# A change to a kernel

A Trainium2 kernel in Tile. Each change is traced through the code before it is run; then its result is given, and at the end why.

## The inputs

From the reference program:

~~~python
kernel_name = 'mk_prb_d2_jaxref_r8_4bf721'
~~~

The reference program's inputs, by name, type and shape:

~~~text
L0_attn_x: float32 [2, 1024, 512]
L0_attn_Wqkv: float32 [512, 384]
L0_attn_bqkv: float32 [384]
L0_attn_Wo: float32 [128, 512]
L0_attn_bo: float32 [512]
L0_ffn_W_res: float32 [16, 512]
L0_ffn_W_pre: float32 [4, 512]
L0_ffn_W_post: float32 [4, 512]
L0_ffn_H_res_base: float32 [4, 4]
L0_ffn_H_pre_base: float32 [4]
L0_ffn_H_post_base: float32 [4]
L0_ffn_gate: float32 [1]
L0_ffn_W_branch: float32 [128, 128]
L1_attn_Wq: float32 [4096, 512]
L1_attn_Wk_down: float32 [256, 512]
L1_attn_Wv_down: float32 [256, 512]
L1_attn_Wk_up: float32 [1024, 256]
L1_attn_Wv_up: float32 [1024, 256]
L1_attn_Wo: float32 [512, 4096]
L1_ffn_weight: float32 [512, 512]
L1_ffn_lora_A: float32 [8, 512, 16]
L1_ffn_lora_B: float32 [8, 16, 512]
L1_ffn_gw1: float32 [32, 512]
L1_ffn_gb1: float32 [32]
L1_ffn_ln_gamma: float32 [32]
L1_ffn_ln_beta: float32 [32]
L1_ffn_gw2: float32 [8, 32]
L1_ffn_gb2: float32 [8]
~~~

## The kernel

This version passes the check below.

~~~python
import itertools
import math
from contextlib import ExitStack
import concourse.bass as bass
import concourse.tile as tile
from concourse import mybir
from concourse._compat import with_exitstack
F16 = mybir.dt.float16
F32 = mybir.dt.float32
AF = mybir.ActivationFunctionType
ALU = mybir.AluOpType
AX = mybir.AxisListType
PSUM = bass.MemoryType.PSUM
P = 128
S = 1024
NB = 2
NT = S // P
H = 512
NC = H // P
NH = 32
NG = 8
NEG = -1e+30
CAPACITY = 768.0
LN_EPS = 1e-5
RMS_EPS = 1.1920929e-07
FB, PB, LB, XB, WB = 4, 3, 3, 4, 9
QR = 32
NR = P // QR
LG = ((0, 1, 2, 3), (4, 5, 6, 7))
MP = (1, 3, 6, 7)
NP = (3, 0, 3, 0, 0, 2, 0, 2)
LP = ((0, 1, 2, 4, 5, 6, 7), (0, 1, 2, 4, 5, 6))
F0 = (((0, 1, 2, 3), (4, 5, 6, 7)), (range(0, 8),))
FP = ((0, 2, 0, 2, 0, 2, 0, 2), (2, 2, 2, 2, 2, 2, 2, 2))
X1 = 7
CA, CB, CC, CD = 4, 1, 1, 3
SK0, SKN, MX0, MXN, LN1 = 1, 116, 122, 74, 198
G0, G1, GL, WT, LX, LA = 16, 200, 3, 220, 231, 240
AVD, WOD = 5, 10
KVN, QN, QNN, QH = 19, 18, 24, 1
FW, FF = 210, 221
BS, BP, BV = 4, 3, 1
CQ, CV = (0, 1), (0, 0)
PSCALE = 16384.0
@with_exitstack
def tile_model(ctx: ExitStack, tc: tile.TileContext, out: bass.AP, a: dict):
    nc = tc.nc
    V, A, G = nc.vector, nc.scalar, nc.gpsimd
    const = ctx.enter_context(tc.tile_pool(name="const", bufs=1))
    sb = ctx.enter_context(tc.tile_pool(name="sb", bufs=2))
    ps = ctx.enter_context(tc.tile_pool(name="ps", bufs=2, space=PSUM))
    count = [0]
    def T(tag, shape, dt=F32, bufs=None):
        count[0] += 1
        kw = {} if bufs is None else {"bufs": bufs}
        return sb.tile(shape, dt, tag=tag, name=f"{tag}_{count[0]}", **kw)
    def C(name, shape, dt=F32):
        return const.tile(shape, dt, tag=name, name=name)
    def PP(shape=(P, 512)):
        count[0] += 1
        return ps.tile(list(shape), F32, tag="pp", name=f"pp_{count[0]}", bufs=BP)
    def bc(ap, axis, n):
        return ap.unsqueeze(axis).to_broadcast(
            [*ap.shape[:axis], n, *ap.shape[axis:]])
    PASSES = ((0, 0), (0, 1), (1, 0))
    def mm3(dst, pairs):
        n = len(pairs)
        for i, (lhs, rhs) in enumerate(pairs):
            for j, (l, r) in enumerate(PASSES):
                nc.tensor.matmul(dst, lhs(l), rhs(r),
                                 start=(i == 0 and j == 0),
                                 stop=(i == n - 1 and j == 2))
    def split_pool(stage, hl_hi, hl_lo, scale):
        first = G.tensor_scalar(stage, stage, scale, 1.0, ALU.mult, ALU.mult)
        G.tensor_scalar(hl_hi, stage, 1.0, 1.0, ALU.mult, ALU.mult)
        G.tensor_tensor(hl_lo, stage, hl_hi, ALU.subtract)
        return first
    def split_dve(src, hl_hi, hl_lo, scale):
        V.tensor_scalar(hl_hi, src, scale, None, ALU.mult)
        V.scalar_tensor_tensor(hl_lo, src, scale, hl_hi, ALU.mult, ALU.subtract)
    def evac(src, hl_hi, hl_lo, scale):
        A.activation(hl_hi, src, AF.Copy, scale=scale)
        return V.scalar_tensor_tensor(hl_lo, src, scale, hl_hi, ALU.mult, ALU.subtract)
    A.preload_act_table_set("natural_log_exp_and_others")
    mask = C("mask", [P, 512], mybir.dt.bfloat16)
    G.memset(mask, 0.0)
    for h in range(NR):
        mh = mask[h * QR:(h + 1) * QR, 512 - QR:512]
        G.affine_select(mh, mh, [[-1, QR]], ALU.is_ge, NEG, base=0, channel_multiplier=1)
    ones = C("ones", [P, P], F16)
    G.memset(ones, 1.0)
    pm = C("pm", [P, 8])
    for e in range(8):
        G.memset(pm[:, e:e + 1], 8.0 - e)
    acc = {}
    def load_x(b):
        for t in range(NT):
            acc[b, t] = C(f"acc{b}_{t}", [P, H])
            nc.sync.dma_start(acc[b, t], a["x"][(b * NT + t) * P:(b * NT + t + 1) * P, :])
    load_x(0)
    w0 = T("cmp", [P, NC * 2 * S], F16, bufs=1)
    cut = [0]
    def part0(*shape):
        n = math.prod(shape)
        v = w0[:, cut[0]:cut[0] + n]
        cut[0] += n
        return v
    wqk0 = part0(NC, 2, 256).rearrange("p (c l n) -> p c l n", c=NC, l=2)
    wv0 = part0(NC, 2, 152).rearrange("p (c l n) -> p c l n", c=NC, l=2)
    wb0 = part0(2, P).rearrange("p (l n) -> p l n", l=2)
    wo0 = T("wo", [P, 2, H], F16, bufs=WB)
    st_v = T("P", [P, NC, 152], bufs=PB)
    nc.sync.dma_start(st_v.rearrange("p c n -> p (c n)"), a["Wvr"])
    consts = C("consts", [P, 385])
    nc.sync.dma_start(consts, a["consts"].partition_broadcast(P))
    base24, gate, gb1 = consts[:, 0:24], consts[:, 24:25], consts[:, 25:57]
    gam, bet, gb2 = consts[:, 57:89], consts[:, 89:121], consts[:, 121:129]
    gw2 = consts[:, 129:385]
    st_qk = T("P", [P, NC, 256], bufs=PB)
    nc.sync.dma_start(st_qk.rearrange("p c n -> p (c n)"), a["Wqk"])
    bqkv = C("bqkv", [P, 3])
    nc.sync.dma_start(bqkv, a["bqkv"])
    st_o = T("P", [P, 5 * P], bufs=PB)
    nc.sync.dma_start(st_o, a["Wbo"])
    bo_st = T("Q", [1, H], bufs=2)
    nc.sync.dma_start(bo_st, a["bo"].unsqueeze(0))
    bo = T("wo", [1, 2, H], F16, bufs=WB)
    row = C("row", [1, P], F16)
    G.memset(row, 32.0)
    gs = C("gs", [P, 2])
    def split_w0a():
        evac(st_v[:, :, 128:152], wv0[:, :, 0, 128:152], wv0[:, :, 1, 128:152], 256.0)
        evac(st_v[:, :, 0:128], wv0[:, :, 0, 0:128], wv0[:, :, 1, 0:128], 8.0)
    def split_w0b():
        evac(st_qk, wqk0[:, :, 0, :], wqk0[:, :, 1, :], 8.0)
        A.activation(bqkv, bqkv, AF.Copy, scale=32.0)
        split_pool(st_o[:, 0:P], wb0[:, 0], wb0[:, 1], 32.0)
        split_pool(st_o[:, P:], wo0[:, 0], wo0[:, 1], 32.0)
        split_pool(bo_st, bo[:, 0], bo[:, 1], 32.0)
        A.activation(gs[:, 1:2], gate, AF.Exp, scale=-1.0)
        V.tensor_scalar(gs[:, 0:1], gs[:, 1:2], 1.0, 4.0, ALU.add, ALU.mult)
        V.reciprocal(gs[:, 0:1], gs[:, 0:1])
        V.tensor_tensor(gs[:, 1:2], gs[:, 1:2], gs[:, 0:1], ALU.mult)
    last_pool, last_row, last_T = [None], [None], [None]
    last_hi, last_lo, last_low = [None], [None], [None]
    def after(*insts):
        st = ExitStack()
        for i in insts:
            st.enter_context(tc.issue_after(i.ins))
        return st
    def behind(i, j, wait=False):
        kind = mybir.DependencyClass.Sync if wait else mybir.DependencyClass.NoSync
        tc.add_manual_dep(i.ins, j.ins.name, mybir.DependencyInfo(
            kind, mybir.DependencyReason.DATA), reason="behind")
    def rsqrt(y, ve, tag):
        t = T(tag, list(ve.shape), bufs=2)
        A.activation(t, ve, AF.Ln)
        A.activation(y, t, AF.Exp, scale=-0.5)
        V.tensor_tensor(t, y, y, ALU.mult)
        V.tensor_tensor(t, t, ve, ALU.mult)
        V.tensor_scalar(t, t, -0.5, 1.5, ALU.mult, ALU.add)
        V.tensor_tensor(y, y, t, ALU.mult)
    def layernorm(b, tag):
        mv = C(f"mv{tag}{b}", [P, NT, 2])
        rs = C(f"rs{tag}{b}", [P, 3, NT])
        return mv, rs
    def layernorm_tiles(b, mv, rs, ts):
        ve = T("ve", [P, NT], bufs=2)
        sl = slice(ts[0], ts[-1] + 1)
        for t in ts:
            st = T("bnst", [P, 6], bufs=2)
            V.bn_stats(st, acc[b, t])
            V.bn_aggr(mv[:, t, :], st)
        V.tensor_scalar(ve[:, sl], mv[:, sl, 1], LN_EPS, None, ALU.add)
        rsqrt(rs[:, 0, sl], ve[:, sl], "rs")
        V.tensor_scalar(rs[:, 2, sl], rs[:, 0, sl], 4.0, None, ALU.mult)
        return V.scalar_tensor_tensor(rs[:, 1, sl], mv[:, sl, 0], -1.0, rs[:, 2, sl],
                                      ALU.mult, ALU.mult)
    def normed_T(b, mv, rs, t, dst, pool, tags=(("f2k", FB), ("wo", WB))):
        xn = T(tags[0][0], [P, NC, P], bufs=tags[0][1])
        xf = xn.rearrange("p c d -> p (c d)")
        hl = T(tags[1][0], [P, NC, 2, P], F16, bufs=tags[1][1])
        if pool > 1:
            A.activation(xf, acc[b, t], AF.Identity, scale=rs[:, 2, t:t + 1], bias=rs[:, 1, t:t + 1])
        elif pool:
            G.tensor_scalar(xf, acc[b, t], rs[:, 2, t:t + 1], rs[:, 1, t:t + 1], ALU.mult, ALU.add)
        else:
            V.tensor_scalar(xf, acc[b, t], rs[:, 2, t:t + 1], rs[:, 1, t:t + 1], ALU.mult, ALU.add)
        last_hi[0] = A.activation(hl[:, :, 0, :], xn, AF.Copy)
        eng = G if pool in (1, 2) else V
        lo = eng.tensor_tensor(hl[:, :, 1, :], xn, hl[:, :, 0, :], ALU.subtract)
        (last_pool if eng is G else last_lo)[0] = lo
        last_T[0] = nc.sync.dma_start_transpose(dst, hl.rearrange("p c l d -> p (c l d)"))
    def proj_T(w, xT, half):
        p = PP()
        sl = slice(4 * half, 4 * half + 4)
        mm3(p, [(lambda l, c=c: w(c, l), lambda r, c=c: xT[:, sl, 2 * c + r, :])
                for c in range(NC)])
        return p
    def srow():
        count[0] += 1
        return ps.tile([P, 512], F32, tag="s", name=f"s_{count[0]}", bufs=BS)
    def rows_scores(q, K, W):
        pieces = [(0, W)] if W <= 512 else [(0, W // 2), (W // 2, W // 2)]
        got = []
        for o, w in pieces:
            pt = srow()
            mm3(pt[:, :w], [(q, lambda r: K[:, r, o:o + w])])
            got.append((o, w, pt))
        return got
    def share(got, n, k, make):
        if k % n == 0:
            got[0] = make()
        return got[0][:, k % n]
    P_of, hl_of = [None], [None]
    def rows_exp(pieces, causal, scale, n, k):
        W = pieces[-1][0] + pieces[-1][1]
        Pm = share(P_of, n, k, lambda: T("P", [P, n, S // n], bufs=PB))
        nm = T("nm", [P, 2], bufs=4)
        last = None
        for k, (o, w, pt) in enumerate(pieces):
            first = 1.0e30 if last is None else last
            if causal and o + w == W:
                last_row[0] = V.tensor_tensor_reduce(Pm[:, o:o + w], pt[:, :w], mask[:, 512 - w:],
                                       -scale, first, ALU.add, ALU.min,
                                       nm[:, k:k + 1])
            else:
                last_row[0] = V.tensor_scalar(Pm[:, o:o + w], pt[:, :w], -scale, first,
                                ALU.mult, ALU.min, accum_out=nm[:, k:k + 1])
            last = nm[:, k:k + 1]
        r = T("r", [P, 2], bufs=4)
        A.activation(Pm[:, :W], Pm[:, :W], AF.Exp, bias=last, scale=-1.0,
                     accum_out=r[:, 0:1])
        return Pm, r, W
    def rows_parts(W, n, k):
        m = -(-W // P)
        hl = share(hl_of, n, k, lambda: T("Phl", [P, n, 2 * S // n], F16, bufs=LB))
        return hl[:, :2 * m * P].rearrange("p (l k) -> p l k", l=2)
    def rows_hi(Pm, r, W, pool, hl):
        V.reciprocal(r[:, 1:2], r[:, 0:1])
        A.activation(r[:, 1:2], r[:, 1:2], AF.Copy, scale=PSCALE)
        if pool:
            A.activation(Pm[:, :W], Pm[:, :W], AF.Copy, scale=r[:, 1:2])
            A.activation(hl[:, 0, :W], Pm[:, :W], AF.Copy)
        else:
            A.activation(hl[:, 0, :W], Pm[:, :W], AF.Copy, scale=r[:, 1:2])
    def rows_lo(Pm, r, W, pool, hl, dst):
        if pool:
            G.tensor_tensor(hl[:, 1, :W], Pm[:, :W], hl[:, 0, :W], ALU.subtract)
        else:
            lo = V.scalar_tensor_tensor(hl[:, 1, :W], Pm[:, :W], r[:, 1:2], hl[:, 0, :W],
                                        ALU.mult, ALU.subtract)
            last_low[0] = lo
        if W < hl.shape[2]:
            behind(G.memset(hl[:, :, W:], 0.0), lo)
        nc.sync.dma_start_transpose(dst, hl.rearrange("p l k -> p (l k)"))
    pending = []
    def row_step(q=None, K=None, W=None, causal=None, scale=None, dst=None, pool=None, n=1, k=0):
        if q is not None:
            pieces = rows_scores(q, K, W)
        old = None
        if pending:
            old = pending.pop()
            rows_hi(*old[:5])
        if q is not None:
            pending.append((*rows_exp(pieces, causal, scale, n, k), pool, rows_parts(W, n, k), dst))
        if old:
            rows_lo(*old)
    def out_tile():
        count[0] += 1
        return ps.tile([P, 512], F32, tag="av", name=f"av_{count[0]}", bufs=BV)
    def attn_out(p, Vh, PT, nj):
        for j in range(nj):
            for k, (l, r) in enumerate(PASSES):
                nc.tensor.matmul(p, Vh(j, l), PT(r * nj + j),
                                 start=(j == 0 and k == 0),
                                 stop=(j == nj - 1 and k == 2))
    SC0 = 1.0 / (math.sqrt(128.0) * 1024.0)
    logit, Hm, sk = {}, {}, {}
    def front0(b, between=lambda: None):
        mv, rs = layernorm(b, "a")
        xT = T("xT", [P, NT, 2 * NC, P], F16, bufs=1)
        for ts in F0[b]:
            layernorm_tiles(b, mv, rs, ts)
            for t in ts:
                if b == 0:
                    tags = ("wq", 4), ("wo", WB)
                    normed_T(b, mv, rs, t, xT[:, t], FP[b][t], tags)
                    if t == X1:
                        with tc.issue_after(last_T[0].ins):
                            load_x(1)
                else:
                    normed_T(b, mv, rs, t, xT[:, t], FP[b][t])
                    between()
            if b == 0 and ts[0] == 0:
                split_w0a()
        lead = [x[0] for x in (last_pool, last_hi, last_lo)]
        ms = T("rms", [P, NT], bufs=2)
        V.tensor_tensor(ms, rs[:, 0], rs[:, 0], ALU.mult)
        V.tensor_tensor(ms, ms, mv[:, :, 1], ALU.mult)
        V.tensor_scalar(ms, ms, RMS_EPS, None, ALU.add)
        rf = T("rf", [P, NT], bufs=2)
        rsqrt(rf, ms, "rs")
        V.tensor_scalar(rf, rf, 1.0 / 1024.0, None, ALU.mult)
        lg = T("lg", [P, NT, 24], bufs=1)
        Vh = T("V", [P, NT, 2, P], F16, bufs=2)
        for t in range(NT):
            p = PP() if t % 2 or b else srow()
            mm3(p[:, :152], [(lambda l, c=c: xT[:, t, 2 * c + l, :],
                              lambda r, c=c: wv0[:, c, r, :]) for c in range(NC)])
            V.scalar_tensor_tensor(lg[:, t, :], p[:, 128:152], rf[:, t:t + 1], base24,
                                   ALU.mult, ALU.add)
            if CV[b]:
                vf = T("y", [P, P], bufs=1)
                A.activation(vf, p[:, 0:128], AF.Copy)
                A.activation(Vh[:, t, 0, :], vf, AF.Copy)
                G.tensor_tensor(Vh[:, t, 1, :], vf, Vh[:, t, 0, :], ALU.subtract)
            else:
                evac(p[:, 0:128], Vh[:, t, 0, :], Vh[:, t, 1, :], 1.0)
            between()
        logit[b] = lg
        hh = C(f"hh{b}", [P, NT, 2, 4])
        l4 = lg[:, :, 16:24].rearrange("p t (k n) -> p t k n", k=2)
        mx = T("hmx", [P, NT, 2], bufs=1)
        V.tensor_reduce(mx, l4, AX.X, ALU.max)
        V.tensor_tensor(hh, l4, bc(mx, 3, 4), ALU.subtract)
        A.activation(hh, hh, AF.Exp)
        V.tensor_reduce(mx, hh, AX.X, ALU.add)
        V.reciprocal(mx, mx)
        V.tensor_tensor(hh, hh, bc(mx, 3, 4), ALU.mult)
        V.tensor_scalar(hh[:, :, 1, :], hh[:, :, 1, :], 1.0 / 128.0, None, ALU.mult)
        if b == 0:
            with after(*lead):
                split_w0b()
        Q = T("Q", [P, 2, S], F16, bufs=2)
        K = T("K", [P, 2, S], F16, bufs=2)
        for half in range(2):
            sl = slice(512 * half, 512 * half + 512)
            for k, dst in ((0, Q), (1, K)):
                p = proj_T(lambda c, l: wqk0[:, c, l, k * P:(k + 1) * P], xT, half)
                if CQ[b]:
                    qf = T("f2k", [P, 512], bufs=FB)
                    A.activation(qf, p, AF.Identity, bias=bqkv[:, k:k + 1])
                    A.activation(dst[:, 0, sl], qf, AF.Copy)
                    G.tensor_tensor(dst[:, 1, sl], qf, dst[:, 0, sl], ALU.subtract)
                    continue
                A.activation(dst[:, 0, sl], p, AF.Identity, bias=bqkv[:, k:k + 1])
                V.scalar_tensor_tensor(dst[:, 1, sl], p, bqkv[:, k:k + 1],
                                       dst[:, 0, sl], ALU.add, ALU.subtract)
        return Q, K, Vh, xT, hh, rs
    def branch0(b, xT, hh, between):
        y4s = []
        for t in range(NT):
            p = PP((P, 4, P))
            for n in range(4):
                mm3(p[:, n], [(lambda l: xT[:, t, 2 * n + l, :], lambda r: wb0[:, r, :])])
            y4 = T("wq", [P, 4, P], bufs=4)
            for n in range(4):
                A.activation(y4[:, n], p[:, n], AF.Copy, scale=hh[:, t, 0, n:n + 1])
            G.tensor_tensor(y4[:, 0:2], y4[:, 0:2], y4[:, 2:4], ALU.add)
            if b == 0 and t % 4 == 0:
                ya = T("ao", [P, 4, P], bufs=2)
            y = T("ysum", [P, P], bufs=8) if b else ya[:, t % 4]
            G.tensor_tensor(y, y4[:, 0], y4[:, 1], ALU.add)
            y4s.append(y)
            between()
        return y4s
    def branch0_add(b, t, y4, hh):
        y = y4
        y4 = T("f2k", [P, 4, P], bufs=FB)
        mul = G.tensor_tensor(y4, bc(y, 1, 4), bc(hh[:, t, 1, :], 2, P), ALU.mult)
        if b:
            behind(mul, last_low[0], True)
        af = acc[b, t]
        G.tensor_tensor(af, af, y4.rearrange("p i c -> p (i c)"), ALU.add)
    def attn0_rows(b, half, Q, K, between=lambda: None):
        PTs = []
        for i in range(4 * half, 4 * half + 4):
            if i % 2 == 0:
                PTs.append(T("PT", [P, 2 * NT, 2, P], F16, bufs=3))
            row_step(lambda l: Q[:, l, i * P:(i + 1) * P], K, S, False, SC0, PTs[-1][:, :, i % 2],
                     i in LP[b])
            between()
        row_step()
        return PTs
    def attn0_out(b, half, Vh, PTs):
        p = out_tile()
        for k in range(2):
            attn_out(p[:, 256 * k:256 * k + 256], lambda j, l: Vh[:, j, l, :],
                     lambda n: PTs[k][:, n].rearrange("p a b -> p (a b)"), NT)
        ao = T("f2k", [P, 512], bufs=FB)
        bv = bqkv[:, 2:3]
        A.activation(ao, p, AF.Identity, bias=bv, scale=1.0 / PSCALE)
        hl = T("wo", [P, 2, 512], F16, bufs=WB)
        A.activation(hl[:, 0], ao, AF.Copy)
        G.tensor_tensor(hl[:, 1], ao, hl[:, 0], ALU.subtract)
        for q in range(4):
            t = 4 * half + q
            p = PP()
            for r in range(2):
                nc.tensor.matmul(p, row, bo[:, r], start=(r == 0), stop=False)
            for k, (l, r) in enumerate(PASSES):
                nc.tensor.matmul(p, hl[:, l, q * P:(q + 1) * P], wo0[:, r, :],
                                 start=False, stop=(k == 2))
            V.scalar_tensor_tensor(acc[b, t], p, 1.0 / 1024.0, acc[b, t], ALU.mult, ALU.add)
    def sinkhorn(b, lg):
        for k, n in enumerate((16, 16, 16, 4, 4, 8)):
            if b == 1 or k not in (1, 5):
                sk[b, k] = T(f"sk{k}", [P, NT, n], bufs=1)
        Hb = Hm[b] = C(f"Hm{b}", [P, NT, 4, 4])
        Z, M = [sk[b, k].rearrange("p t (i j) -> p t i j", j=4) for k in (0, 2)]
        aa, bb = sk[b, 3], sk[b, 4]
        f2 = lambda x: x.rearrange("p t i j -> p (t i) j")
        f1 = lambda x: x.rearrange("p t i -> p (t i)")
        cols = lambda x: x.rearrange("p t i j -> p t j i")
        def over_i(x):
            return bc(x, 2, 4)
        def over_j(x):
            return bc(f1(x), 2, 4)
        V.tensor_scalar(Z.rearrange("p t i j -> p t (i j)"), lg[:, :, 0:16], 10.0, None, ALU.mult)
        yield
        V.tensor_reduce(aa, Z, AX.X, ALU.max)
        V.tensor_tensor(f2(Z), f2(Z), over_j(aa), ALU.subtract)
        A.activation(M, Z, AF.Exp)
        V.tensor_reduce(aa, M, AX.X, ALU.add)
        A.activation(aa, aa, AF.Ln)
        V.tensor_tensor(f2(Z), f2(Z), over_j(aa), ALU.subtract)
        V.tensor_reduce(bb, cols(Z), AX.X, ALU.max)
        V.tensor_tensor(Z, Z, over_i(bb), ALU.subtract)
        A.activation(M, Z, AF.Exp)
        V.tensor_reduce(bb, cols(M), AX.X, ALU.add)
        A.activation(bb, bb, AF.Ln)
        V.tensor_tensor(Z, Z, over_i(bb), ALU.subtract)
        chain = chain_dve if b == 0 else chain_pool
        yield from chain(b, Z, M, aa, bb, over_i, over_j, f2)
        V.tensor_scalar(Hb, M if b else M.rearrange("p t j i -> p t i j"), gs[:, 0:1], None, ALU.mult)
        for n in range(4):
            V.tensor_scalar(Hb[:, :, n, n], Hb[:, :, n, n], gs[:, 1:2], None, ALU.add)
    def chain_pool(b, Z, M, aa, bb, over_i, over_j, f2):
        Kt = sk[b, 1].rearrange("p t (i j) -> p t i j", j=4)
        h2 = sk[b, 5].rearrange("p t (i j) -> p t i j", j=2)
        h3 = h2.rearrange("p t i j -> p t (i j)").rearrange("p t (k j) -> p t k j", k=2)
        A.activation(Kt, Z, AF.Exp)
        x = Kt
        yield
        for it in range(1, 50):
            if x is not Kt:
                G.tensor_tensor(M, Kt, over_i(bb), ALU.mult)
            G.tensor_tensor(h2, x[:, :, :, 0:2], x[:, :, :, 2:4], ALU.add)
            G.tensor_tensor(aa, h2[:, :, :, 0], h2[:, :, :, 1], ALU.add)
            x = M
            yield
            V.reciprocal(aa, aa)
            G.tensor_tensor(f2(M), f2(Kt), over_j(aa), ALU.mult)
            G.tensor_tensor(h3, x[:, :, 0:2, :], x[:, :, 2:4, :], ALU.add)
            G.tensor_tensor(bb, h3[:, :, 0, :], h3[:, :, 1, :], ALU.add)
            yield
            V.reciprocal(bb, bb)
            if it == 25:
                A.activation(aa, aa, AF.Ln)
                A.activation(bb, bb, AF.Ln)
                V.tensor_tensor(f2(Z), f2(Z), over_j(aa), ALU.add)
                V.tensor_tensor(Z, Z, over_i(bb), ALU.add)
                A.activation(Kt, Z, AF.Exp)
                x = Kt
        V.tensor_tensor(M, M, over_i(bb), ALU.mult)
    def chain_dve(b, Z, M, aa, bb, over_i, over_j, f2):
        bank = srow()[:, :NT * 32].rearrange("p (k t i j) -> p k t i j", k=2, i=4, j=4)
        Kt, KT = bank[:, 0], bank[:, 1]
        def kernels():
            A.activation(Kt, Z, AF.Exp)
            A.activation(KT, Kt.rearrange("p t i j -> p t j i"), AF.Copy)
        kernels()
        x = Kt
        yield
        for it in range(1, 50):
            if x is not Kt:
                V.tensor_tensor(M, Kt, over_i(bb), ALU.mult)
            V.tensor_reduce(aa, x, AX.X, ALU.add)
            V.reciprocal(aa, aa)
            x = M
            yield
            V.tensor_tensor(M, KT, over_i(aa), ALU.mult)
            V.tensor_reduce(bb, M, AX.X, ALU.add)
            V.reciprocal(bb, bb)
            if it == 25:
                A.activation(aa, aa, AF.Ln)
                A.activation(bb, bb, AF.Ln)
                V.tensor_tensor(f2(Z), f2(Z), over_j(aa), ALU.add)
                V.tensor_tensor(Z, Z, over_i(bb), ALU.add)
                kernels()
                x = Kt
            yield
        V.tensor_tensor(f2(M), f2(M), over_j(bb), ALU.mult)
    xr_more, last_mix, last_stt, last_rs = {}, [], [None], []
    def mix0_units(b, t, rs, pool):
        got = {}
        def load():
            if b == 0 and t >= 4:
                if t % 2 == 0:
                    xr_more[t] = T("P", [P, 2, H], bufs=PB)
                xr = got["xr"] = xr_more[t & ~1][:, t % 2]
            else:
                xr = got["xr"] = T("xr", [P, H], bufs=XB)
            with after(t0):
                nc.sync.dma_start(xr, a["x"][(b * NT + t) * P:(b * NT + t + 1) * P, :])
            if b == 0:
                A.activation(xr, xr, AF.Identity, scale=rs[:, 2, t:t + 1], bias=rs[:, 1, t:t + 1])
                if not pool:
                    got["d"] = srow() if t < 4 else PP()
                    A.activation(got["d"], acc[b, t], AF.Copy)
                return
            with tc.issue_after(p0.ins):
                behind(G.tensor_scalar(xr, xr, rs[:, 2, t:t + 1], rs[:, 1, t:t + 1], ALU.mult, ALU.add),
                       last_low[0], True)
        def stream(j):
            if b == 0 and (not pool or j > 1):
                with after(*(last_rs[:1] if pool else last_rs[1:] if j else last_mix)):
                    stream_at(j)
            else:
                stream_at(j)
        def stream_at(j):
            xj = got["xr"][:, j * P:(j + 1) * P]
            by = [Hm[b][:, t, i, j:j + 1] for i in range(NC)]
            if pool:
                m = T("f2k", [P, H], bufs=FB)
                for i in range(NC):
                    A.activation(m[:, i * P:(i + 1) * P], xj, AF.Copy, scale=by[i])
                add = G.tensor_tensor(acc[b, t], acc[b, t], m, ALU.add)
                if b:
                    behind(add, last_low[0], True)
                return
            for i in range(NC):
                sl = slice(i * P, (i + 1) * P)
                dst = acc[b, t] if j == NC - 1 else got["d"]
                last_stt[0] = V.scalar_tensor_tensor(dst[:, sl], xj, by[i], got["d"][:, sl], ALU.mult, ALU.add)
        return [load] + [lambda j=j: stream(j) for j in range(NC)]
    SC1 = 1.0 / (math.sqrt(128.0) * 128.0)
    xT1, cmp, last_lat = {}, {}, [None]
    def lat_weights():
        wl = T("PT", [P, 4, 2, NC, P], F16, bufs=3)
        for mc in range(4):
            st = T("f2k", [P, NC, P], bufs=FB)
            nc.gpsimd.dma_start(st, a["Wlat"][mc])
            split_pool(st, wl[:, mc, 0], wl[:, mc, 1], 32.0)
        return wl
    def lat_block(b, wl, th):
        return proj_T(lambda c, l: wl[:, l, c, :], xT1[b], th)
    def lat_evac(b, mc, th, p):
        cm = cmp[b]
        for hh in range(2):
            h = 2 * mc + hh
            for par in range(2):
                src = p[hh * 64:hh * 64 + 64, :].rearrange("p (m a e) -> p e a m", a=4, e=2)[:, par]
                dst = cm[par * 64:par * 64 + 64, :, :, h * P + 64 * th:h * P + 64 * th + 64]
                last_lat[0] = evac(src, dst[:, :, 0, :], dst[:, :, 1, :], 0.125)
    def latents(b):
        cmp[b] = T("cmp", [P, NC, 2, S], F16, bufs=1)
    def lat_w(mc):
        st = T("f2k", [P, NC, P], bufs=FB)
        nc.gpsimd.dma_start(st, a["Wlat"][mc])
        w1 = T("wo", [P, 2, NC, P], F16, bufs=WB)
        split_pool(st, w1[:, 0], w1[:, 1], 32.0)
        return w1
    def fetch(src):
        st = T("f2k", [P, 512], bufs=FB)
        nc.gpsimd.dma_start(st, src)
        return st
    def parts_of(st, tag, scale, bufs):
        hl = T(tag, [P, 2, 512], F16, bufs=bufs)
        behind(split_pool(st, hl[:, 0], hl[:, 1], scale), last_low[0] or last_row[0], True)
        return hl
    def kv(b, g):
        got = {}
        def load():
            got["st"] = fetch(a["Wup"][g])
        def split():
            w = parts_of(got["st"], "wo", 32.0, WB)
            got["w"] = w.rearrange("p l (s c d) -> p l s c d", s=2, c=2)
            got["K"] = T("K", [P, 2, S], F16, bufs=2)
            got["V"] = T("V", [P, 2, NT, P], F16, bufs=2)
        def keys(half):
            w, K, cm = got["w"], got["K"], cmp[b]
            sl = slice(512 * half, 512 * half + 512)
            p = PP()
            mm3(p, [(lambda l, c=c: w[:, l, 0, c, :],
                     lambda r, c=c: cm[:, c, r, sl]) for c in range(2)])
            evac(p, K[:, 0, sl], K[:, 1, sl], 1.0 / 64.0)
        def values(half):
            w, Vh, cm = got["w"], got["V"], cmp[b]
            p = PP((P, 4, P))
            for q in range(4):
                t = 4 * half + q
                mm3(p[:, q], [(lambda l, c=c: cm[:, 2 + c, l, t * P:(t + 1) * P],
                               lambda r, c=c: w[:, r, 1, c, :]) for c in range(2)])
            sl = slice(4 * half, 4 * half + 4)
            evac(p, Vh[:, 0, sl], Vh[:, 1, sl], 1.0 / 64.0)
        fs = [load, split] + [lambda f=f, h=h: f(h) for f in (keys, values) for h in range(2)]
        return got, fs
    def qproj(b, w, Q, hh, half):
        p = proj_T(lambda c, l: w[:, l, c, :], xT1[b], half)
        evac(p.rearrange("p (b q) -> p b q", q=QR), Q[:, 0, :, hh, :], Q[:, 1, :, hh, :], 0.125)
    def wo_block(b, t, ao, wos, last):
        p = PP()
        mm3(p, [(lambda l, h=h: ao[:, l, h, :],
                 lambda r, h=h: wos[h][:, r, :]) for h in range(4)])
        V.scalar_tensor_tensor(acc[b, t], p, 1.0 / 256.0, acc[b, t], ALU.mult, ALU.add)
        if last:
            nc.scalar.dma_start(out[(b * NT + t) * P:(b * NT + t + 1) * P, :], acc[b, t])
    def group_av(Vh, PT, c, k, p):
        attn_out(p.rearrange("p (h b q) -> p b h q", h=4, q=QR)[:, 2 * k:2 * k + 2].rearrange(
                     "p b h q -> p h b q"), lambda j, l: Vh[:, l, j, :],
                 lambda n: PT[:, n].rearrange("p b (h q) -> p h b q", q=QR), c + 1)
        if k == 0:
            return None
        ao = T("ao", [P, 2, 4, P], F16, bufs=2)
        hi, lo = [ao[:, l].rearrange("p h q -> p (h q)") for l in range(2)]
        evac(p, hi, lo, 1.0 / PSCALE)
        return ao
    qw = {}
    def fetch_q(g, hh):
        qw[g, hh] = fetch(a["Wq"][4 * (g % NG) + hh])
    def split_q(g, hh):
        qw[g, hh] = parts_of(qw[g, hh], "wq", 32.0, 4).rearrange("p l (c d) -> p l c d", c=NC)
    def load_q(g, hh):
        fetch_q(g, hh)
        split_q(g, hh)
    def layer1_attn(kv0, start, extra):
        N, NS = NB * NG, S // QR
        fill = {}
        def at(g, s, f):
            g, s = g + s // NS, s % NS
            fill.setdefault((g, s), []).append(f)
        kvs, Qs, PTs, avs, aos, wos = [{} for _ in range(6)]
        def q_unit(g, u):
            half, hh = divmod(u, 4)
            if hh == 0:
                Qs[g, half] = T("Q", [P, 2, NS // 2, 4, QR], F16, bufs=2)
            qproj(g // NG, qw[g, hh], Qs[g, half], hh, half)
        def fetch_wo(g, hh):
            n = 4 * (g % NG) + hh
            wos[g, hh] = fetch(a["WoT"][n * P:(n + 1) * P, :])
        def split_wo(g, hh):
            wos[g, hh] = parts_of(wos[g, hh], "wo", 32.0, WB)
        def av(g, c, k):
            if k == 0:
                avs[g, c] = out_tile()
            aos[g, c] = group_av(kvs[g]["V"], PTs[g, 2 * c + k], c, k, avs[g, c])
        def wo(g, c):
            wo_block(g // NG, c, aos[g, c], [wos[g, h] for h in range(4)], g % NG == NG - 1)
        kvs[0], fs = kv0
        start(fs[2:], lambda u: q_unit(0, u))
        for hh in range(4):
            fetch_wo(0, hh)
            split_wo(0, hh)
        for g in range(N):
            if g + 1 < N:
                new = (g + 1) % NG == 0
                kvs[g + 1], fs = kv((g + 1) // NG, (g + 1) % NG)
                at(g, KVN - 2 if new else 1, fs[0])
                for k, f in enumerate(fs[1:]):
                    at(g, KVN + 2 * k if new else 1 + 4 * k + 2 * (k == 0), f)
                for hh in range(4):
                    at(g, 5 + 4 * hh, lambda g=g, hh=hh: fetch_q(g + 1, hh))
                    at(g, 7 + 4 * hh, lambda g=g, hh=hh: split_q(g + 1, hh))
                for u in range(4):
                    at(g, QNN + 2 * u if new else QN + 4 * u, lambda g=g, u=u: q_unit(g + 1, u))
                for hh in range(4):
                    s = 26 + 2 * hh if new else 22 + 3 * hh
                    at(g, s - 2, lambda g=g, hh=hh: fetch_wo(g + 1, hh))
                    at(g, s, lambda g=g, hh=hh: split_wo(g + 1, hh))
            for u in range(4):
                at(g, QH + (1 if (g + 1) % NG == 0 else 3) * u, lambda g=g, u=u: q_unit(g, 4 + u))
            for c in range(NT):
                for k in range(2):
                    at(g, 4 * c + 2 * k + AVD, lambda g=g, c=c, k=k: av(g, c, k))
                at(g, 4 * c + WOD, lambda g=g, c=c: wo(g, c))
        for k, fs in extra.items():
            fill[k] = fs + fill.get(k, [])
        for g in range(N + 1):
            for s in range(NS):
                if g < N:
                    c, r = divmod(s, NR)
                    n = 4 if c < 2 else 2 if c < 4 else 1
                    if c < 4 and r == 0:
                        PT = T("PT", [P, 2 * (c + 1), NR, P], F16, bufs=3)
                        for k in range(2):
                            PTs[g, 2 * c + k] = PT[:, :, 2 * k:2 * k + 2]
                    elif c >= 4 and r % 2 == 0:
                        PTs[g, s // 2] = T("PT", [P, 2 * (c + 1), 2, P], F16, bufs=3)
                    Qt, q0 = Qs[g, s // (NS // 2)], s % (NS // 2)
                    row_step(lambda l: Qt[:, l, q0].rearrange("p h q -> p (h q)"),
                             kvs[g]["K"], QR * (s + 1), True, SC1, PTs[g, s // 2][:, :, r % 2], False, n, r)
                elif pending:
                    row_step()
                for f in fill.pop((g, s), []):
                    f()
        assert not fill, sorted(fill)
    ohs, wts = {}, {}
    def gating_w():
        st = T("f2k", [P, NC, 32], bufs=FB)
        nc.gpsimd.dma_start(st, a["gw1T"])
        hl = C("gw1", [P, NC, 2, 32], F16)
        split_dve(st, hl[:, :, 0, :], hl[:, :, 1, :], 32.0)
        return hl
    def gating_h(h, t, gw1, xt):
        p = PP()[:, :32]
        mm3(p, [(lambda l, c=c: xt[:, 2 * c + l, :],
                 lambda r, c=c: gw1[:, c, r, :]) for c in range(NC)])
        V.scalar_tensor_tensor(h[:, t], p, 1.0 / 128.0, gb1, ALU.mult, ALU.add)
    def gating(b, h):
        sq = T("f2k", [P, NT, 32], bufs=FB)
        m = T("gm", [P, NT], bufs=1)
        rs = T("grs", [P, NT], bufs=1)
        V.tensor_reduce(m, h, AX.X, ALU.add)
        V.tensor_scalar(m, m, 1.0 / 32.0, None, ALU.mult)
        V.tensor_tensor(h, h, bc(m, 2, 32), ALU.subtract)
        yield
        V.tensor_tensor(sq, h, h, ALU.mult)
        V.tensor_reduce(m, sq, AX.X, ALU.add)
        V.tensor_scalar(m, m, 1.0 / 32.0, LN_EPS, ALU.mult, ALU.add)
        rsqrt(rs, m, "rs")
        yield
        V.tensor_tensor(h, h, bc(rs, 2, 32), ALU.mult)
        V.tensor_tensor(h, h, bc(gam, 1, NT), ALU.mult)
        V.tensor_tensor(h, h, bc(bet, 1, NT), ALU.add)
        V.tensor_scalar(h, h, 0.0, None, ALU.max)
        gt = T("gt", [P, NT, 8], bufs=1)
        for e in range(8):
            V.tensor_tensor(sq, h, bc(gw2[:, e * 32:(e + 1) * 32], 1, NT), ALU.mult)
            V.tensor_reduce(gt[:, :, e], sq, AX.X, ALU.add)
            if e % 2:
                yield
        V.tensor_tensor(gt, gt, bc(gb2, 1, NT), ALU.add)
        oh = C(f"oh{b}", [P, NT, 2, 8])
        tv = T("tv", [P, 2, NT], bufs=1)
        eq = T("eq", [P, NT, 8], bufs=1)
        for k in range(2):
            V.tensor_reduce(tv[:, k], gt, AX.X, ALU.max)
            V.tensor_tensor(eq, gt, bc(tv[:, k], 2, 8), ALU.is_equal)
            V.tensor_tensor(eq, eq, bc(pm, 1, NT), ALU.mult)
            V.tensor_reduce(m, eq, AX.X, ALU.max)
            V.tensor_tensor(oh[:, :, k, :], eq, bc(m, 2, 8), ALU.is_equal)
            yield
            if k == 0:
                V.scalar_tensor_tensor(gt, oh[:, :, 0, :], NEG, gt, ALU.mult, ALU.add)
        tg = C(f"tg{b}", [P, 2, NT])
        V.tensor_tensor(tg[:, 1], tv[:, 1], tv[:, 0], ALU.subtract)
        A.activation(tg[:, 1], tg[:, 1], AF.Exp)
        V.tensor_scalar(m, tg[:, 1], 1.0, None, ALU.add)
        V.reciprocal(tg[:, 0], m)
        V.tensor_tensor(tg[:, 1], tg[:, 1], tg[:, 0], ALU.mult)
        cs = T("cs", [P, 16], bufs=2)
        V.tensor_reduce(cs, oh.rearrange("p t k e -> p (k e) t"), AX.X, ALU.add)
        ch = C(f"ch{b}", [P, 16], F16)
        V.tensor_copy(ch, cs)
        ohs[b] = (oh, tg, ch)
    def weights_of():
        p = PP()
        for b in range(NB):
            nc.tensor.matmul(p[:, :16], ones, ohs[b][2], start=(b == 0), stop=(b == NB - 1))
        al = C("al", [P, 16])
        V.tensor_scalar(al, p[:, :16], CAPACITY, None, ALU.is_le)
        for b in range(NB):
            oh, tg, _ = ohs[b]
            w = C(f"wt{b}", [P, NT, 8])
            u = T("wtu", [P, NT, 8], bufs=1)
            for k, d in ((0, w), (1, u)):
                V.tensor_tensor(d, oh[:, :, k, :], bc(tg[:, k], 2, 8), ALU.mult)
                V.tensor_tensor(d, d, bc(al[:, 8 * k:8 * k + 8], 1, NT), ALU.mult)
            V.tensor_tensor(w, w, u, ALU.add)
            wts[b] = w
    ffw = {}
    ffw_parts = [(a["WmT"][c * P:(c + 1) * P, :], 64.0) for c in range(NC)]
    ffw_parts += [(a["loraA"], 4.0), (a["loraB"], 16.0)]
    def ffn_fetch(k):
        ffw[k] = fetch(ffw_parts[k][0])
    def ffn_split(k):
        if k == 0:
            ffw["w"] = T("cmp", [P, 6, 2, H], F16, bufs=1)
        w = ffw["w"][:, k]
        behind(split_pool(ffw[k], w[:, 0], w[:, 1], ffw_parts[k][1]), last_low[0], True)
        ffw["ABCDEF"[k]] = w
    def ffn_block(b, t):
        xT = xT1[b]
        pa = PP()
        la = ffw["E"].rearrange("p l (c d) -> p l c d", c=NC)
        mm3(pa[:, :P], [(lambda l, c=c: xT[:, t, 2 * c + l, :],
                         lambda r, c=c: la[:, r, c, :]) for c in range(NC)])
        tw = T("tw", [P, 8, 16], bufs=1)
        V.scalar_tensor_tensor(tw, pa[:, :P].rearrange("p (e r) -> p e r", r=16), 1.0 / 16.0,
                               bc(wts[b][:, t, :], 2, 16), ALU.mult, ALU.mult)
        hl = T("twhl", [P, 2, P], F16, bufs=1)
        split_dve(tw.rearrange("p e r -> p (e r)"), hl[:, 0], hl[:, 1], 1.0)
        tT = T("twT", [P, 2, P], F16, bufs=1)
        nc.sync.dma_start_transpose(tT, hl.rearrange("p l d -> p (l d)"))
        p = PP()
        mm3(p, [(lambda l, c=c: xT[:, t, 2 * c + l, :],
                 lambda r, c=c: ffw["ABCD"[c]][:, r, :]) for c in range(NC)]
            + [(lambda l: tT[:, l, :], lambda r: ffw["F"][:, r, :])])
        V.scalar_tensor_tensor(acc[b, t], p, 1.0 / 256.0, acc[b, t], ALU.mult, ALU.add)
    f0, ln1 = {}, {}
    f0[0] = front0(0)
    p0, t0 = last_pool[0], last_T[0]
    wl = lat_weights()
    chain0 = sinkhorn(0, logit[0])
    def adv(n):
        for _ in range(n):
            next(chain0, None)
    adv(3)
    PTs = attn0_rows(0, 0, *f0[0][:2], lambda: adv(CA))
    ys0 = branch0(0, *f0[0][3:5], lambda: adv(CB))
    attn0_out(0, 0, f0[0][2], PTs)
    PTs = attn0_rows(0, 1, *f0[0][:2], lambda: adv(CA))
    attn0_out(0, 1, f0[0][2], PTs)
    for t in range(NT):
        branch0_add(0, t, ys0[t], f0[0][4])
    f0[1] = front0(1, lambda: adv(CC))
    y4s = branch0(1, *f0[1][3:5], lambda: adv(CB))
    kv0 = kv(0, 0)
    for half in range(2):
        if half:
            kv0[1][0]()
            kv0[1][1]()
        for hh in (2 * half, 2 * half + 1):
            load_q(0, hh)
        PTs = attn0_rows(1, half, *f0[1][:2], lambda: adv(CD))
        attn0_out(1, half, f0[1][2], PTs)
    adv(200)
    def new_xT(b):
        xT1[b] = T("xT", [P, NT, 2 * NC, P], F16, bufs=1)
    def xT_tile(b, t, pool):
        normed_T(b, *ln1[b], t, xT1[b][:, t], pool, (("f2k", FB), ("wo", WB)) if b else
                 (("xr", XB), ("wo", WB)))
    def tile_of(b, t):
        d = T("wo", [P, 2 * NC, P], F16, bufs=WB)
        normed_T(b, *ln1[b], t, d, True, (("f2k", FB), ("xr", XB)))
        return d
    new_xT(0)
    ln1[0] = layernorm(0, "b")
    for k, ts in enumerate(LG):
        units = [mix0_units(0, t, f0[0][5], t in MP) for t in ts]
        for fs in itertools.zip_longest(*units):
            for f in fs:
                f()
        last_mix[:] = [last_stt[0]]
        stt = layernorm_tiles(0, *ln1[0], ts)
        for t in ts:
            xT_tile(0, t, NP[t])
        last_rs[:] = [last_hi[0], stt]
    def start(kvf, q):
        latents(0)
        for mc in range(4):
            lat_evac(0, mc, 0, lat_block(0, wl[:, mc], 0))
        for u in range(4):
            q(u)
        for mc in range(4):
            lat_evac(0, mc, 1, lat_block(0, wl[:, mc], 1))
        for f in kvf:
            f()
    gw1 = gating_w()
    chain = sinkhorn(1, logit[1])
    def late_norm():
        ln1[1] = layernorm(1, "b")
        layernorm_tiles(1, *ln1[1], range(NT))
    extra = {}
    def put(h, s, f):
        s += NT * h
        extra.setdefault((s // (S // QR), s % (S // QR)), []).append(f)
    def chain_step():
        with tc.issue_after(last_low[0].ins):
            next(chain, None)
    for k in range(102):
        put(0, SK0 + k * SKN // 102, chain_step)
    for t in range(NT):
        for k, f in enumerate(mix0_units(1, t, f0[1][5], True)):
            put(0, MX0 + MXN * (4 * t + max(k - 1, 0)) // 32, f)
    for t in range(NT):
        put(1, 2 * t, lambda t=t: branch0_add(1, t, y4s[t], f0[1][4]))
    hs, gates, dts, lw = {}, {}, {}, {}
    def gate_start(b):
        hs[b] = T("xr", [P, NT, 32], bufs=XB)
        gates[b] = gating(b, hs[b])
    def gate_step(b):
        next(gates[b], None)
    for b, s in ((0, G0), (1, G1)):
        put(0, s, lambda b=b: gate_start(b))
        for t in range(NT):
            if b == 0:
                put(0, s + t, lambda t=t: gating_h(hs[0], t, gw1, xT1[0][:, t]))
            else:
                put(0, s + t, lambda t=t: dts.update({t: tile_of(1, t)}))
                put(0, s + t + GL, lambda t=t: gating_h(hs[1], t, gw1, dts[t]))
        for k in range(10):
            put(0, s + NT + GL + k, lambda b=b: gate_step(b))
    put(0, LN1, late_norm)
    put(0, WT, weights_of)
    put(0, LX, lambda: new_xT(1))
    for t in range(NT):
        put(0, LX + t, lambda t=t: xT_tile(1, t, t % 2 == 1))
    def lat_unit(mc, th):
        if mc + th == 0:
            latents(1)
        lat_evac(1, mc, th, lat_block(1, lw[mc], th))
    for mc in range(4):
        put(0, LA + 2 * mc - 4, lambda mc=mc: lw.update({mc: lat_w(mc)}))
        for th in range(2):
            put(0, LA + 2 * mc + th, lambda mc=mc, th=th: lat_unit(mc, th))
    for k in range(6):
        for s in (FW, 8 * 58 + 2):
            put(0, s + 2 * k - 2, lambda k=k: ffn_fetch(k))
            put(0, s + 2 * k, lambda k=k: ffn_split(k))
    for t in range(NT):
        put(0, FF + t, lambda t=t: ffn_block(0, t))
        put(60, 4 * t + 3, lambda t=t: ffn_block(1, t))
    layer1_attn(kv0, start, extra)
def kernel(**inputs):
    import numpy as np
    import concourse.bacc as bacc
    from concourse.bass_utils import run_bass_kernel_spmd
    g = {k: np.asarray(v) for k, v in inputs.items()}
    c = np.ascontiguousarray
    kd = g["L1_attn_Wk_down"].reshape(NG, 32, H)
    vd = g["L1_attn_Wv_down"].reshape(NG, 32, H)
    lat = np.concatenate([kd, vd], axis=1).reshape(4, P, NC, P)
    res = np.concatenate([g["L0_ffn_W_res"], g["L0_ffn_W_pre"], g["L0_ffn_W_post"]]).T
    up = np.stack([g["L1_attn_Wk_up"].reshape(NG, P, 2, P),
                   g["L1_attn_Wv_up"].reshape(NG, P, 2, P)])
    arrays = {
        "x": g["L0_attn_x"].reshape(NB * S, H),
        "Wvr": np.concatenate([g["L0_attn_Wqkv"][:, 256:384], res], axis=1)
        .reshape(NC, P, 152).transpose(1, 0, 2).reshape(P, -1),
        "Wqk": g["L0_attn_Wqkv"][:, 0:256].reshape(NC, P, 256).transpose(1, 0, 2).reshape(P, -1),
        "bqkv": g["L0_attn_bqkv"].reshape(3, P).T,
        "Wbo": np.concatenate([g["L0_ffn_W_branch"], g["L0_attn_Wo"]], axis=1),
        "bo": g["L0_attn_bo"],
        "consts": np.concatenate([g[n].reshape(-1) for n in (
            "L0_ffn_H_res_base", "L0_ffn_H_pre_base", "L0_ffn_H_post_base", "L0_ffn_gate",
            "L1_ffn_gb1", "L1_ffn_ln_gamma", "L1_ffn_ln_beta", "L1_ffn_gb2", "L1_ffn_gw2")]),
        "Wq": g["L1_attn_Wq"].reshape(NH, P, NC, P).transpose(0, 3, 2, 1).reshape(NH, P, H),
        "Wlat": lat.transpose(0, 3, 2, 1),
        "Wup": up.transpose(1, 4, 0, 3, 2).reshape(NG, P, H),
        "WoT": g["L1_attn_Wo"].T,
        "WmT": g["L1_ffn_weight"].T,
        "loraA": g["L1_ffn_lora_A"].transpose(1, 0, 2).reshape(NC, P, P).transpose(1, 0, 2).reshape(P, H),
        "loraB": g["L1_ffn_lora_B"].reshape(P, H),
        "gw1T": g["L1_ffn_gw1"].reshape(32, NC, P).transpose(2, 1, 0),
    }
    nc = bacc.Bacc("TRN2", target_bir_lowering=False, num_devices=1)
    feed, aps = {}, {}
    for name, v in arrays.items():
        feed[f"in_{name}"] = c(v)
        aps[name] = nc.dram_tensor(f"in_{name}", feed[f"in_{name}"].shape, F32,
                                   kind="ExternalInput").ap()
    out = nc.dram_tensor("out_0", (NB * S, H), F32, kind="ExternalOutput").ap()
    with tile.TileContext(nc, schedule_with_timeline_sim=True) as tc:
        tile_model(tc, out, aps)
    r = run_bass_kernel_spmd(nc, [feed], core_ids=[0])
    return r.results[0]["out_0"].reshape(NB, S, H)
~~~

## The check

Each version is built for the chip and then run in the instruction-level simulator with its race detector on. The run must end, and the outputs must be finite and agree with the reference within bounds. A version can fail by a data race, a semaphore race, a deadlock, NaN or inf, wrong values, a read of memory that it has not written, or a refusal by the build. The simulator fills memory that was never written with NaN and refuses most reads of bytes that still belong to an earlier tile. Tile gives a tile its slot at its first write; tiles of one tag take their slots in the order in which the code first writes them, while other ready work may be reordered; a deadlock over slots is found when the kernel is built.

## Change 1, to the kernel above

~~~diff
--- before.py
+++ after.py
@@ -34,11 +34,13 @@
 FP = ((0, 2, 0, 2, 0, 2, 0, 2), (2, 2, 2, 2, 2, 2, 2, 2))
 X1 = 7
 CA, CB, CC, CD = 4, 1, 1, 3
-SK0, SKN, MX0, MXN, LN1 = 1, 116, 122, 74, 198
-G0, G1, GL, WT, LX, LA = 16, 200, 3, 220, 231, 240
+SK0, SKN, MX0, MXN, LN1 = 1, 116, 119, 65, 187
+G0, GL, WT, LX, LA = 6, 3, 220, 231, 240
+G1 = (188, 190, 192, 194, 197, 200, 202, 205)
+G2 = 209
 AVD, WOD = 5, 10
 KVN, QN, QNN, QH = 19, 18, 24, 1
-FW, FF = 210, 221
+FW, FF = ((210, 212, 213, 215, 216, 218), tuple(8 * 58 + 2 + 2 * k for k in range(6))), 221
 BS, BP, BV = 4, 3, 1
 CQ, CV = (0, 1), (0, 0)
 PSCALE = 16384.0
@@ -164,33 +166,44 @@
         mv = C(f"mv{tag}{b}", [P, NT, 2])
         rs = C(f"rs{tag}{b}", [P, 3, NT])
         return mv, rs
-    def layernorm_tiles(b, mv, rs, ts):
+    def layernorm_tile(b, mv, t):
+        st = T("bnst", [P, 6], bufs=2)
+        V.bn_stats(st, acc[b, t])
+        V.bn_aggr(mv[:, t, :], st)
+    def layernorm_tiles(b, mv, rs, ts, stats=True):
         ve = T("ve", [P, NT], bufs=2)
         sl = slice(ts[0], ts[-1] + 1)
-        for t in ts:
-            st = T("bnst", [P, 6], bufs=2)
-            V.bn_stats(st, acc[b, t])
-            V.bn_aggr(mv[:, t, :], st)
+        for t in ts if stats else ():
+            layernorm_tile(b, mv, t)
         V.tensor_scalar(ve[:, sl], mv[:, sl, 1], LN_EPS, None, ALU.add)
         rsqrt(rs[:, 0, sl], ve[:, sl], "rs")
         V.tensor_scalar(rs[:, 2, sl], rs[:, 0, sl], 4.0, None, ALU.mult)
         return V.scalar_tensor_tensor(rs[:, 1, sl], mv[:, sl, 0], -1.0, rs[:, 2, sl],
                                       ALU.mult, ALU.mult)
-    def normed_T(b, mv, rs, t, dst, pool, tags=(("f2k", FB), ("wo", WB))):
+    def normed_T(b, mv, rs, t, dst, pool, tags=(("f2k", FB), ("wo", WB)), later=None):
         xn = T(tags[0][0], [P, NC, P], bufs=tags[0][1])
         xf = xn.rearrange("p c d -> p (c d)")
         hl = T(tags[1][0], [P, NC, 2, P], F16, bufs=tags[1][1])
         if pool > 1:
             A.activation(xf, acc[b, t], AF.Identity, scale=rs[:, 2, t:t + 1], bias=rs[:, 1, t:t + 1])
         elif pool:
-            G.tensor_scalar(xf, acc[b, t], rs[:, 2, t:t + 1], rs[:, 1, t:t + 1], ALU.mult, ALU.add)
+            xg = G.tensor_scalar(xf, acc[b, t], rs[:, 2, t:t + 1], rs[:, 1, t:t + 1], ALU.mult, ALU.add)
+            if later is not None:
+                behind(xg, last_low[0], True)
         else:
             V.tensor_scalar(xf, acc[b, t], rs[:, 2, t:t + 1], rs[:, 1, t:t + 1], ALU.mult, ALU.add)
         last_hi[0] = A.activation(hl[:, :, 0, :], xn, AF.Copy)
         eng = G if pool in (1, 2) else V
-        lo = eng.tensor_tensor(hl[:, :, 1, :], xn, hl[:, :, 0, :], ALU.subtract)
-        (last_pool if eng is G else last_lo)[0] = lo
-        last_T[0] = nc.sync.dma_start_transpose(dst, hl.rearrange("p c l d -> p (c l d)"))
+        def low():
+            lo = eng.tensor_tensor(hl[:, :, 1, :], xn, hl[:, :, 0, :], ALU.subtract)
+            if eng is G and later is not None:
+                behind(lo, last_low[0], True)
+            (last_pool if eng is G else last_lo)[0] = lo
+            last_T[0] = nc.sync.dma_start_transpose(dst, hl.rearrange("p c l d -> p (c l d)"))
+        if later is None:
+            low()
+        else:
+            later(low)
     def proj_T(w, xT, half):
         p = PP()
         sl = slice(4 * half, 4 * half + 4)
@@ -556,12 +569,8 @@
                 last_lat[0] = evac(src, dst[:, :, 0, :], dst[:, :, 1, :], 0.125)
     def latents(b):
         cmp[b] = T("cmp", [P, NC, 2, S], F16, bufs=1)
-    def lat_w(mc):
-        st = T("f2k", [P, NC, P], bufs=FB)
-        nc.gpsimd.dma_start(st, a["Wlat"][mc])
-        w1 = T("wo", [P, 2, NC, P], F16, bufs=WB)
-        split_pool(st, w1[:, 0], w1[:, 1], 32.0)
-        return w1
+    def lat_w(st):
+        return parts_of(st, "wo", 32.0, WB).rearrange("p l (c d) -> p l c d", c=NC)
     def fetch(src):
         st = T("f2k", [P, 512], bufs=FB)
         nc.gpsimd.dma_start(st, src)
@@ -829,12 +838,12 @@
     adv(200)
     def new_xT(b):
         xT1[b] = T("xT", [P, NT, 2 * NC, P], F16, bufs=1)
-    def xT_tile(b, t, pool):
+    def xT_tile(b, t, pool, later=None):
         normed_T(b, *ln1[b], t, xT1[b][:, t], pool, (("f2k", FB), ("wo", WB)) if b else
-                 (("xr", XB), ("wo", WB)))
-    def tile_of(b, t):
+                 (("xr", XB), ("wo", WB)), later)
+    def tile_of(b, t, later):
         d = T("wo", [P, 2 * NC, P], F16, bufs=WB)
-        normed_T(b, *ln1[b], t, d, True, (("f2k", FB), ("xr", XB)))
+        normed_T(b, *ln1[b], t, d, True, (("f2k", FB), ("xr", XB)), later)
         return d
     new_xT(0)
     ln1[0] = layernorm(0, "b")
@@ -860,9 +869,12 @@
             f()
     gw1 = gating_w()
     chain = sinkhorn(1, logit[1])
+    def late_stats(t):
+        if t == 0:
+            ln1[1] = layernorm(1, "b")
+        layernorm_tile(1, ln1[1][0], t)
     def late_norm():
-        ln1[1] = layernorm(1, "b")
-        layernorm_tiles(1, *ln1[1], range(NT))
+        layernorm_tiles(1, *ln1[1], range(NT), False)
     extra = {}
     def put(h, s, f):
         s += NT * h
@@ -875,6 +887,7 @@
     for t in range(NT):
         for k, f in enumerate(mix0_units(1, t, f0[1][5], True)):
             put(0, MX0 + MXN * (4 * t + max(k - 1, 0)) // 32, f)
+        put(0, MX0 + MXN * (4 * t + 3) // 32 + 3, lambda t=t: late_stats(t))
     for t in range(NT):
         put(1, 2 * t, lambda t=t: branch0_add(1, t, y4s[t], f0[1][4]))
     hs, gates, dts, lw = {}, {}, {}, {}
@@ -883,33 +896,37 @@
         gates[b] = gating(b, hs[b])
     def gate_step(b):
         next(gates[b], None)
-    for b, s in ((0, G0), (1, G1)):
+    lows = {}
+    for b, s in ((0, G0), (1, G1[0])):
         put(0, s, lambda b=b: gate_start(b))
         for t in range(NT):
             if b == 0:
                 put(0, s + t, lambda t=t: gating_h(hs[0], t, gw1, xT1[0][:, t]))
             else:
-                put(0, s + t, lambda t=t: dts.update({t: tile_of(1, t)}))
-                put(0, s + t + GL, lambda t=t: gating_h(hs[1], t, gw1, dts[t]))
+                put(0, G1[t], lambda t=t: dts.update({t: tile_of(1, t, lambda f: lows.update({t: f}))}))
+                put(0, G1[t] + 1, lambda t=t: lows.pop(t)())
+                put(0, G1[t] + GL + 1, lambda t=t: gating_h(hs[1], t, gw1, dts[t]))
         for k in range(10):
-            put(0, s + NT + GL + k, lambda b=b: gate_step(b))
+            put(0, (G2 if b else s + NT + GL) + k, lambda b=b: gate_step(b))
     put(0, LN1, late_norm)
     put(0, WT, weights_of)
     put(0, LX, lambda: new_xT(1))
     for t in range(NT):
-        put(0, LX + t, lambda t=t: xT_tile(1, t, t % 2 == 1))
+        put(0, LX + t, lambda t=t: xT_tile(1, t, t % 2 == 1, lambda f: lows.update({t: f})))
+        put(0, LX + t + 1, lambda t=t: lows.pop(t)())
     def lat_unit(mc, th):
         if mc + th == 0:
             latents(1)
         lat_evac(1, mc, th, lat_block(1, lw[mc], th))
     for mc in range(4):
-        put(0, LA + 2 * mc - 4, lambda mc=mc: lw.update({mc: lat_w(mc)}))
+        put(0, LA + 2 * mc - 6, lambda mc=mc: lw.update({mc: fetch(a["Wlat"][mc])}))
+        put(0, LA + 2 * mc - 4, lambda mc=mc: lw.update({mc: lat_w(lw[mc])}))
         for th in range(2):
             put(0, LA + 2 * mc + th, lambda mc=mc, th=th: lat_unit(mc, th))
     for k in range(6):
-        for s in (FW, 8 * 58 + 2):
-            put(0, s + 2 * k - 2, lambda k=k: ffn_fetch(k))
-            put(0, s + 2 * k, lambda k=k: ffn_split(k))
+        for s in FW:
+            put(0, s[k] - 2, lambda k=k: ffn_fetch(k))
+            put(0, s[k], lambda k=k: ffn_split(k))
     for t in range(NT):
         put(0, FF + t, lambda t=t: ffn_block(0, t))
         put(60, 4 * t + 3, lambda t=t: ffn_block(1, t))
~~~

### Trace

1. The hunks, in order:
 - Constants: `MX0, MXN, LN1` become 119, 65, 187; `G0` becomes 6. `G1` becomes a tuple, `G2` = 209 is new, and `FW` becomes two tuples.
 - `layernorm_tile` is split out of `layernorm_tiles`, with a `stats` flag (tag `bnst`).
 - `normed_T` gains `later`: the low part and the transpose can be deferred. The Pool ops then wait on `last_low[0]`.
 - `lat_w` now takes a fetched stage and goes through `parts_of` (tags `f2k`, `wo`).
 - `xT_tile` and `tile_of` pass `later`.
 - `late_stats` is new, put 3 slots after each mix tile's end.
 - Gate puts: `tile_of` at `G1[t]`, its low part at `G1[t] + 1`, `gating_h` at `G1[t] + GL + 1`. `xT_tile` gets a low put one slot later; Wlat fetches precede their splits by two; the ffn puts index `s[k]`.

2. Mix and statistics times. The chain's last step is at 1 + 101*116//102 = 115. `chain_pool` plus the head gives 100 yields, so the 101st `next` of 102 finishes `Hm[1]`. The first mix load is at 119. Tile 7's last stream is at 119 + 65*31//32 = 181, its statistics at 184, `late_norm` at 187, the first `tile_of` at 188. `late_stats(0)` creates `ln1[1]` at 119+6+3 = 128, before `ln1[1][0]` is read for the other tiles. `branch0_add(1, t)` runs at 8..22, before all of this. This closes.

3. Deferred closures. Is `lows.pop(t)()` ever before its update, or bound to the wrong t? The inner `lambda f: lows.update({t: f})` sits inside `lambda t=t`, so t is fixed per tile. Update is at `G1[t]`, pop at `G1[t]+1`; the last gate pop is at 206 and the `LX` updates begin at 231, so keys do not collide. `low` captures `eng`, `xn`, `hl` and `dst`. With `pool` True, `pool > 1` is false and `xg` is bound. `behind(xg, last_low[0], True)` names an already traced Vector instruction, so that edge by itself makes no cycle of dependencies.

4. Early gating with `G0` = 6. `gating_h` for batch 0 runs at 6..13, the generator at 17..26. `sq` (tag `f2k`, 4 slots) is written at 18 and last read at 22. Beside it are the fourth q stage (17..19), a momentary `branch0_add` tile, and a wo stage from 20: at most three live. It fits.

5. Second gating. `gating_h(hs[1], 7)` is at 205+4 = 209 and was put before the `gate_step` at 209. There are 8 yields, so the ninth step, at 217, sets `ohs[1]`, before `WT` = 220. The ffn `cmp` tile is first written at 210; the last reader of `cmp[0]` is `values(1)` of group 7, at slot 17 of group 6, that is 209. At 211 `f2k` holds `sq`, the q stage, ffn 1 and ffn 2: four, the limit, and no overflow.

6. Tag `xr` (4 slots): `hs[1]` plus one `hl` per tile. Each `hl` is written at `G1[t]` and its transpose is traced at `G1[t]+1`, before the next tile, so two are live. This closes.

7. Tag `wo` (`WB` = 9): do the moved `d` tiles still fit? The steady users:
 - `wos[5, 0..3]` are last read by `wo(5, 7)`, at 160+38 = 198 (group 6, s = 6).
 - `wos[6, 0..3]` are split at 160 + 22 + 3hh = 182, 185, 188, 191 and read until 230.
 - The `kv(7)` weight is split by `at(g, 1 + 4*k + 2*(k == 0))` with k = 0, at s = 3 of group 6, that is 195. `keys(0)` is at s = 5, that is 197, and `values(1)` at 209.
 From 195 to 198 these alone are 4+4+1 = 9, all nine slots.

8. The `d` tiles are first written by the deferred transpose at 189, 191, 193, 195, 198, 201, 203, 206. `gating_h` last reads them at 192, 194, 196, 198, 201, 204, 206, 209. Under the old constants the first `d` came at 200, after `wo(5, 7)`; there `wos[6]` and the kv weight make 5 and at most four `d` were live, since each `gating_h` is put before the `tile_of` of its slot. That total is exactly 9.

9. Does an excess by itself lock? At 191, `d1` is the ninth, and `wos[6,3]` must wait for `d0`. Its release is `gating_h(0)` at 192, whose `pp` tile comes after none that needs `wos[6,3]`. Other ready work may pass the waiting split, so this clears. At 193 `d2` waits for `d1`, freed at 194; the `pp` users between, `q_unit(6, 4)` at 193, need `wq` tiles and `xT1`, not `wo`. At 195 `d3` waits for `d2`, freed by `gating_h(2)` at 196; nothing in between needs a later `wo` tile. These are delays only.

10. The kv weight at 195. `fill[k] = fs + fill.get(k, [])` puts extras first, so `d3`'s transpose is coded before `parts_of(got["st"], "wo", 32.0, WB)`. Once `d3` has `d2`'s slot, the nine slots hold `wos[5]` x4, `wos[6]` x4 and `d3`. The kv weight must wait for one of them:
 - `d3` is freed by `gating_h(hs[1], 3, ...)` at 194+3+1 = 198.
 - `wos[5]` is freed by `wo_block` for (5, 7) at 198.
 - `wos[6]` is freed only at 230.

11. Can either 198 release run first? Both write a new `PP()` tile, tag `pp`. Tiles of one tag are first written in code order. `keys(0)` at 197 calls `p = PP()` earlier and its first write is `mm3(p, [(lambda l, c=c: w[:, l, 0, c, :], ...`, which reads the kv weight. So `keys(0)` waits for the kv weight, the kv weight for a `wo` slot, the slot for `gating_h(3)` or `wo(5, 7)`, and both of those for `keys(0)`'s `pp` first write. `BP` = 3 free slots do not help, because the order is fixed. The cycle is closed.

12. Could another `wo` slot be free? `wo0`, `bo` and the layer 0 tiles are last read in `attn0_out` and the early `normed_T` calls. The `lat_w` tiles start at 236 and the `xT_tile` low parts at 231. They neither add to nor relieve the count. A slot would be free only if one of the nine were dead by 197, and steps 7 and 8 show each with a later reader.

13. Remaining places. `lat_w` fetches at `LA-6`, before the split at `LA-4`; `parts_of` gives [P, 2, 512] F16, rearranged to `p l c d`, matching `wl[:, l, c, :]` in `lat_block`. Operands stay legal: Pool touches SBUF only, as the PSUM page of the Trainium skill requires. No value fault was found.

14. Forecast: values, closures and operands hold. The fault is the `wo` tag at 195, where `d3` takes the slot that the group 7 kv weight needs while both possible releases stand behind `keys(0)` in `pp` order. It follows from code order and not from timing, so the build should report a slot deadlock first.

Verdict before the run: it deadlocks (chance of passing: 13 in 100).

### Result

The version deadlocked.

~~~text
DeadlockException: Deadlock detected!
Tile wo_1863_10902 (needed by I-10904, InstTensorScalarPtr from kernel.py::77) is waiting for a slot of tag 'wo' of pool 'sb' (bufs=9); all of that tag's slots are held by wo_1499_8994, wo_1526_9113, wo_1553_9258, wo_1580_9394, wo_1749_10300, wo_1773_10404, wo_1805_10560, wo_1832_10690, wo_1855_10840.
Tile ao_1924_11215 (needed by I-11216, InstActivation from kernel.py::84) is waiting for a slot of tag 'ao' of pool 'sb' (bufs=2); all of that tag's slots are held by ao_1862_10899, ao_1893_11067.
Tile av_1940_11296 (needed by I-11297, InstMatmult from kernel.py::288) is waiting for a slot of tag 'av' of pool 'ps' (bufs=1); all of that tag's slots are held by av_1909_11132.
Tile xr_1937_11264 (needed by I-11266, InstActivation from kernel.py::195) is waiting for a slot of tag 'xr' of pool 'sb' (bufs=4); all of that tag's slots are held by xr_1801_10554, xr_1879_10969, xr_1902_11088, xr_1917_11157.
Tile f2k_1972_11473 (needed by I-11474, InstDMACopy from kernel.py::576) is waiting for a slot of tag 'f2k' of pool 'sb' (bufs=4); all of that tag's slots are held by f2k_1848_10794, f2k_1936_11263, f2k_1939_11294, f2k_1960_11403.
Tile wq_1951_11366 (needed by I-11368, InstTensorScalarPtr from kernel.py::77) is waiting for a slot of tag 'wq' of pool 'sb' (bufs=4); all of that tag's slots are held by wq_1686_9990, wq_1723_10178, wq_1891_11045, wq_1923_11205.
If the tiles on a line above must be live at the same time, raise bufs= for their tag or give some of them another tag.
  line 973, in kernel: with tile.TileContext(nc, schedule_with_timeline_sim=True) as tc:
~~~

## Trying a fix

Step 11 found this fault. In the message, wo_1863 is the kv weight of group 7, needed by split_pool at line 77. wo_1499 to wo_1580 and wo_1749 to wo_1832 are wos[5] and wos[6], and wo_1855 is d3. The other lines follow from that stall.

~~~diff
--- before.py
+++ after.py
@@ -843,5 +843,5 @@
                  (("xr", XB), ("wo", WB)), later)
     def tile_of(b, t, later):
-        d = T("wo", [P, 2 * NC, P], F16, bufs=WB)
+        d = T("xr", [P, 2 * NC, P], F16, bufs=XB)
         normed_T(b, *ln1[b], t, d, True, (("f2k", FB), ("xr", XB)), later)
         return d
~~~

With the d tiles gone, wo needs 4+4+1 = 9 slots at 195. Tag xr then holds hs[1], one hl and at most two d tiles, as at 195 and 203: exactly its four slots. All are 2 KiB or less per partition, so space is unchanged. The mix tiles of xr end at 181. The recounted f2k peak is four at 211. The tight xr count and an untested later section remain the risks. Chance of passing: 86 in 100.

The patched version passed the check.

The run confirms that with `d` on tag `xr` the build and the simulator check end well; the patched version was not run on a chip. The patch cures the slot cycle and keeps the change's early `G1` times. It gives up the spare room of `xr`, whose four slots are all taken at 193, 195 and 203. The run shows that the counts suffice, not how tight each one is. No other place needs mending.

## Why change 1 failed

The deciding rule, stated under the check, is that one tag's tiles are first written in code order. A full tag is therefore more than a delay when the instruction that would free a slot sits behind the waiting tile in the order of another tag. The message reports the `wo` shortage but not the `pp` link, so that link is read from the code.

Before the change, the `tile_of` tiles began at slot 200, after `wo(5, 7)` at 198 had released `wos[5]`. That distance protected the group 7 key/value weight.

On a chip. The build stops while the instructions are being ordered, so no program exists and nothing reaches a chip.

The trace in hindsight. Right cause. Steps 10 and 11 decided it, on the nine-slot count of steps 7 and 8.

Step 8 is false in "at most four `d` were live" and "That total is exactly 9": with `gating_h(t)` coded before `tile_of(t + 3)`, three are live and the total is 8. Step 12 is false in "the `xT_tile` low parts at 231": `LX + t + 1` makes the first 232. Neither touches the cycle.

The first result settles that `d3` rather than the weight takes the last slot. The `pp` order of step 11 fits the message but is not named there. The patched version passed with the `d` tiles off `wo`, which agrees with the count. No step rested on left-out lines.

To carry over. When a change moves the first writes or last reads of tiles, recount their tag's slots at each new time, together with the older tiles still unread. Then check whether the instruction that frees a slot must come after the waiting one, through data or through a tag's first-write order, as with `pp` here.
